# A change to a kernel

A Trainium2 kernel in Tile for eight cores. Each change is traced through the code before it is run; then its result is given, and at the end why.

## The inputs

From the reference program:

~~~python
kernel_name = 'mk_macaron_d1_jaxref_r8_df00b2'
~~~

The reference program's inputs, by name, type and shape, before any split over the cores:

~~~text
L0_attn_x: bfloat16 [4, 512, 128]
L0_attn_Wq: bfloat16 [128, 128]
L0_attn_Wk: bfloat16 [128, 128]
L0_attn_Wv: bfloat16 [128, 128]
L0_ffn_ln1_g: bfloat16 [128]
L0_ffn_ln1_b: bfloat16 [128]
L0_ffn_ln2_g: bfloat16 [128]
L0_ffn_ln2_b: bfloat16 [128]
L0_ffn_wq: bfloat16 [128, 128]
L0_ffn_bq: bfloat16 [128]
L0_ffn_wk: bfloat16 [128, 128]
L0_ffn_bk: bfloat16 [128]
L0_ffn_wv: bfloat16 [128, 128]
L0_ffn_bv: bfloat16 [128]
L0_ffn_wo: bfloat16 [128, 128]
L0_ffn_bo: bfloat16 [128]
L0_ffn_gate_w: bfloat16 [128, 8]
L0_ffn_gate_b: bfloat16 [8]
L0_ffn_w1: bfloat16 [8, 128, 512]
L0_ffn_b1: bfloat16 [8, 512]
L0_ffn_w2: bfloat16 [8, 512, 128]
L0_ffn_b2: bfloat16 [8, 128]
~~~

## The kernel

This version passes the check below. Parts that the changes do not touch are left out, as marked.

~~~python
import math
import concourse.bass as bass
from concourse import mybir
from concourse.libnrt import (
    TRN2_NUM_CORES_PER_NODE as NODE,
    PhysicalAddress,
    get_dma_mask_from_physical,
    logical_to_physical_core_id,
)
from concourse.kernels.custom_comms.operand import DstId, remote_transfer
F32 = mybir.dt.float32
F16 = mybir.dt.float16
BF = mybir.dt.bfloat16
I32 = mybir.dt.int32
U32 = mybir.dt.uint32
A = mybir.ActivationFunctionType
O = mybir.AluOpType
X = mybir.AxisListType.X
EPS = 1e-5
SH = 0.25
NEG = -30000.0
C1 = 35.0
RMAX, RMIN = 1e30, 1e-30
TINY = 1e-37
# ... lines 25 to 27 left out
NE = 8
E = mybir.EngineType
def input_shard_spec():
    return {}
def _arms(tc, engines):
    for arm in tc.SwitchCoreId(engines, n=2 * NODE):
        yield arm, arm.logical % 8
def _send(cc, arm, rank, sem, src, dst, n_eng):
    base = arm.logical - arm.logical % 8
    pd = logical_to_physical_core_id(base + rank, arm.node_id_4, trn_type="TRN2")
    m = get_dma_mask_from_physical(arm.pa.phys, pd)
    es = [e for e in range(16) if m >> e & 1][:n_eng]
    assert len(es) == n_eng
    pa = PhysicalAddress.from_phys(pd)
    cc.remote_dma_fused(
        [
            remote_transfer(
                dst_ids=[DstId(rid=pa.rid, pnc=pa.pnc)],
                dma_engine_mask=sum(1 << e for e in es),
                remote_sem=sem.sem,
                src=src,
                dst=dst,
            )
        ]
    )
QC = [0, 2]
PH = [[0, 1], [2, 3]]
class Kern:
    def __init__(self, tc, ins, out, cp, wp, ps_s, ps_m, ps_v):
        self.tc, self.nc, self.ins, self.out = tc, tc.nc, ins, out
        self.cp, self.wp, self.ps_s, self.ps_m, self.ps_v = cp, wp, ps_s, ps_m, ps_v
    def mps(self, shape, dt=F32):
        return self.ps_m.tile(shape, dt, tag="m", name="m")[:]
    def load(self):
        nc, tc, cp, ins = self.nc, self.tc, self.cp, self.ins
        p = lambda n: ins["L0_ffn_" + n]
        w = {n: cp.tile([128, 128], BF, name=n) for n in ("wk", "wq", "wv", "wo", "Wq", "Wk", "Wv")}
        self.w = w
        self.vb = cp.tile([128, 8], BF, name="vb")
        self.gw = cp.tile([128, 8], BF, name="gw")
        self.row = cp.tile([1, 128 + 8], BF, name="row")
        o = 0
        self.b1b = [cp.tile([128, 2048], BF, name=f"b1b{i}") for i in range(2)]
        self.b2n = cp.tile([8, 128], BF, name="b2n")
        self.bor, o = cp.tile([128, 128], BF, name="bor"), o + 128
        self.gbr = self.row[:, o : o + 8]
        self.w1 = [cp.tile([128, 4, 512], BF, name=f"w1{i}") for i in range(2)]
        self.w2 = cp.tile([128, 8, 4, 128], BF, name="w2")
# ... lines 76 to 78 left out
        S, G = nc.sync, nc.gpsimd
# ... lines 80 to 99 left out
        S.dma_start(out=self.gbr, in_=one(p("gate_b")[:]))
        S.dma_start(out=self.w2[:], in_=p("w2")[:, :, :].rearrange("e (p c) h -> p e c h", c=4))
        S.dma_start(out=self.b2n[:], in_=p("b2")[:, :])
        for n in ("Wq", "Wk", "Wv"):
            S.dma_start(out=w[n][:], in_=ins["L0_attn_" + n][:, :])
    def consts(self):
        nc, tc, cp = self.nc, self.tc, self.cp
        G, V = nc.gpsimd, nc.vector
        nc.scalar.preload_act_table_set("natural_log_exp_and_others")
        mk = cp.tile([128, 4, 4], F16, name="mk")
        G.memset(mk[:], 1.0)
        G.affine_select(out=mk[:], in_=mk[:], compare_op=O.is_ge, fill=0.0, base=0, pattern=[[-8, 4], [-32, 4]], channel_multiplier=1)
        G.affine_select(out=mk[:], in_=mk[:], compare_op=O.is_ge, fill=0.0, base=7, pattern=[[8, 4], [32, 4]], channel_multiplier=-1)
        self.ident = cp.tile([128, 128], F16, name="ident")
        G.memset(self.ident[:], 1.0)
        G.affine_select(out=self.ident[:], in_=self.ident[:], compare_op=O.is_equal, fill=0.0, base=0, pattern=[[-1, 128]], channel_multiplier=1)
        self.warm = cp.tile([128, 512], F16, name="warm")
        V.memset(self.warm[:], 0.0)
        self.eps = cp.tile([128, 2], F32, name="epst")
        V.memset(self.eps[:, 0:1], EPS)
        V.memset(self.eps[:, 1:2], EPS * EPS)
        self.mc1 = cp.tile([128, 1], F32, name="mc1")
        V.memset(self.mc1[:], -C1)
        self.mh2 = cp.tile([128, 4], F32, name="mh2")
        V.memset(self.mh2[:], -0.5)
        self.one1 = cp.tile([1, 128], F16, name="one1")
        V.memset(self.one1[:], 1.0)
        self.onesh = cp.tile([1, 128], F16, name="onesh")
        V.memset(self.onesh[:], 1.0 / (128.0 * SH))
        self.R = cp.tile([128, 68], F32, name="R")
        V.memset(self.R[:], 1.0)
        self.vaugp = [[cp.tile([128, 2, 8, 2, 9], F16, name=f"vaug{f}{c}") for c in range(2)] for f in range(2)]
        self.vaug = [[self.vaugp[f][c // 2][:, c % 2] for c in range(4)] for f in range(2)]
        self.vaug2p = [cp.tile([128, 2, 129], F16, name=f"vaug2{c}") for c in range(2)]
# ... lines 134 to 136 left out
        self.vec = cp.tile([128, 6], F32, name="vec")
        self.g1, self.b1, self.g2, self.b2, self.bq, self.bv = (self.vec[:, i : i + 1] for i in range(6))
        self.M = cp.tile([128, 16, 128], F16, name="M")
        self.mk = mk
    def masks(self, gs):
        for g in gs:
            self.nc.vector.tensor_copy(self.M[:, 4 * g : 4 * g + 4, :], self.mk[:, :, g].unsqueeze(2).to_broadcast([128, 4, 128]))
    def consts1(self):
        G = self.nc.gpsimd
        self.nc.vector.tensor_copy(self.vec[:, 0:2], self.vb[:, 0:2])
        G.tensor_copy(self.vec[:, 4:5], self.vb[:, 4:5])
    def consts2(self):
        nc, tc, cp = self.nc, self.tc, self.cp
        G, V = nc.gpsimd, nc.vector
        G.tensor_copy(self.vec[:, 2:4], self.vb[:, 2:4])
        self.identb = cp.tile([128, 128], BF, name="identb")
        G.tensor_copy(self.identb[:], self.ident[:])
        self.iot = cp.tile([128, 8], F32, name="iot")
        G.iota(self.iot[:], pattern=[[1, 8]], base=0, channel_multiplier=0, allow_small_or_imprecise_dtypes=True)
        self.mask0 = cp.tile([128, 2, 2, 128], F16, name="mask0")
        G.memset(self.mask0[:], 0.0)
        for i in range(2):
            G.affine_select(out=self.mask0[:, i, i, :], in_=self.mask0[:, i, i, :], compare_op=O.is_ge, fill=NEG, base=0, pattern=[[1, 128]], channel_multiplier=-1)
        for arm, r in _arms(tc, [mybir.EngineType.Pool]):
            h = r & 1
            G.memset(self.mask0[:, 0, 1, :], NEG if h else 0.0)
            G.memset(self.mask0[:, 1, 0, :], 0.0 if h else NEG)
        for c in range(4):
            G.memset(self.vaug2[c], 1.0)
            G.memset(self.vaug[1][c], 1.0)
    def fold_ln2(self):
        cp, nc = self.cp, self.nc
        d = cp.tile([128, 1], F32, name="dcol")
        nc.gpsimd.tensor_scalar(d[:], self.b2, 1.0 / SH, None, op0=O.mult)
        nc.gpsimd.tensor_tensor(d[:], d[:], self.g2, op=O.subtract)
        nc.gpsimd.tensor_scalar(d[:], d[:], 1.0 / 128.0, None, op0=O.mult)
        self.D = cp.tile([128, 128], F16, name="Dm")
        nc.gpsimd.tensor_scalar(self.D[:], self.ident[:], self.g2, d[:], op0=O.mult, op1=O.add)
    def fill(self, k):
        for _ in range(k):
            self.nc.tensor.matmul(self.spare, lhsT=self.warm[:, 0:128], rhs=self.warm[:, 0:128], start=False, stop=False, skip_group_check=True)
    def warm_up(self, k, last=False):
        for i in range(k):
            n = 512 if last and i == k - 1 else 160
            self.nc.tensor.matmul(self.Vb[:, 0:n], lhsT=self.warm[:, 0:128], rhs=self.warm[:, 0:n], start=True, stop=True, skip_group_check=True)
    def prep_attn2(self):
        nc, cp = self.nc, self.cp
        t = self.mps([128, 2, 128], BF)
        nc.tensor.transpose(t[:, 0, :], self.w["Wq"][:], self.identb[:])
        nc.tensor.transpose(t[:, 1, :], self.w["Wk"][:], self.identb[:])
        wt = cp.tile([128, 2, 128], BF, name="wqkT")
        nc.vector.tensor_copy(wt[:], t[:])
        yield
        a = self.mps([128, 128])
        nc.tensor.matmul(a[:], lhsT=wt[:, 0, :], rhs=wt[:, 1, :], start=True, stop=True)
        self.A2 = cp.tile([128, 128], F16, name="A2")
        nc.vector.tensor_scalar(self.A2[:], a[:], ISQ128, None, op0=O.mult)
    def prep_out(self):
        nc, cp = self.nc, self.cp
        b = self.mps([128, 128])
        nc.tensor.matmul(b[:], lhsT=self.vb[:, 5:6].to_broadcast([128, 128]), rhs=self.w["wo"][:], start=True, stop=True)
        self.bo2 = cp.tile([128, 128], F32, name="bo2")
        nc.vector.tensor_tensor(self.bo2[:], b[:], self.bor[:], op=O.add)
    def prep_moe(self):
        nc, cp = self.nc, self.cp
        self.W1 = [cp.tile([128, 512], F16, name=f"W1s{e}") for e in range(8)]
        self.GW = cp.tile([128, 8], F16, name="GWs")
        for e in range(8):
            c = self.mps([128, 512])
            nc.tensor.matmul(c[:], lhsT=self.D[:], rhs=self.w1[e // 4][:, e % 4, :], start=True, stop=True)
            nc.vector.scalar_tensor_tensor(self.W1[e][:], self.b1b[e // 4][:, e % 4 * 512 : e % 4 * 512 + 512], 1.0 / (128.0 * SH), c[:], op0=O.mult, op1=O.add)
            yield
            if e == 4:
# ... lines 210 to 217 left out
        yield
        self.a2 = self.prep_attn2()
        next(self.a2)
        yield
    def stats(self, mv, src, n=128):
        nc = self.nc
        st = self.wp.tile([128, 6], F32, tag="st", name="st", bufs=6)
        nc.vector.bn_stats(st[0:n], src)
        nc.vector.bn_aggr(mv, st[0:n])
    def rstd(self, out, var, n=128, k=1, double=False, act=True):
        nc = self.nc
        l = self.wp.tile([128, 4], F32, tag="ln", name="ln", bufs=8)[0:n, 0:k]
        if act:
            bias = self.eps[0:n, 1:2] if double else self.eps[0:n, 0:1]
            nc.scalar.activation(l, var, A.Ln, scale=1.0 + EPS if double else 1.0, bias=bias)
            nc.scalar.activation(out, l, A.Exp, scale=-0.5)
        else:
            if double:
                nc.vector.tensor_scalar(l, var, 1.0 + EPS, EPS * EPS, op0=O.mult, op1=O.add)
            else:
                nc.vector.tensor_scalar(l, var, EPS, None, op0=O.add)
            nc.gpsimd.tensor_tensor(out, l, self.mh2[0:n, 0:k], op=O.pow)
    def new_ffn(self, f, xs, qc, tag=""):
        cp = self.cp
        s = type("S", (), {})()
        s.f, s.xs, s.qc = f, xs, qc
        s.kTp = [cp.tile([128, 2, 128], F16, name=f"kT{tag}{f}{c}") for c in range(2)]
        s.kT = [s.kTp[c // 2][:, c % 2] for c in range(4)]
        s.Q = [cp.tile([128, 16, 128], F16, name=f"Q{tag}{f}{t}") for t in range(len(qc))]
        s.h0 = [cp.tile([128, 128], F32, name=f"h0{tag}{f}{t}") for t in range(len(qc))]
        s.tag = tag
        s.st, s.sums, s.ready = {}, {}, set()
        return s
    def front_mv(self, s, cs):
        k = len(cs)
        s.var = getattr(s, "var", {})
        mv = self.cp.tile([128, k, 2], F32, name=f"mvf{s.tag}{s.f}{cs[0]}")
        r = self.cp.tile([128, k], F32, name=f"rf{s.tag}{s.f}{cs[0]}")
        r0 = self.cp.tile([128, k], F32, name=f"r0f{s.tag}{s.f}{cs[0]}")
        for i, c in enumerate(cs):
            self.stats(mv[:, i, :], s.xs[c])
            s.var[c] = mv[:, i, 1:2]
            s.st[c] = (mv[:, i, 0:1], r[:, i : i + 1], r0[:, i : i + 1])
        s.sums[cs[0]] = mv, r, r0
    def front_rstd(self, s, cs, act):
        k = len(cs)
        mv, r, r0 = s.sums[cs[0]]
        self.rstd(r[:], mv[:, :, 1], k=k, double=True, act=act)
        self.rstd(r0[:], mv[:, :, 1], k=k, act=act)
    def front_stats(self, s, cs, act):
        self.front_mv(s, cs)
        self.front_rstd(s, cs, act)
    def front(self, s, c, act, between=None):
        nc, wp = self.nc, self.wp
        s.ready.add(c)
        x = s.xs[c]
        mu, r1, r0 = s.st[c]
        xn = wp.tile([128, 128], F16, tag="xnf", name="xnf", bufs=4)
        nc.vector.tensor_scalar(xn[:], x, mu, r1, op0=O.subtract, op1=O.mult)
        tp = self.mps([128, 128], F16)
        nc.tensor.transpose(tp[:], xn[:], self.ident[:])
        if between:
            between()
        hnT = wp.tile([128, 128], F16, tag="hnT", name="hnT", bufs=3)
        if act:
            nc.scalar.activation(hnT[:], tp[:], A.Identity, scale=self.g1, bias=self.b1)
        else:
            nc.vector.tensor_scalar(hnT[:], tp[:], self.g1, self.b1, op0=O.mult, op1=O.add)
        qt = s.qc.index(c) if c in s.qc else None
        n = 128 if qt is not None else 0
        kq = self.mps([128, 2, 128])
        if n:
# ... lines 290 to 293 left out
        if n:
            qb = wp.tile([128, 128], F16, tag="qb", name="qb")
            nc.vector.tensor_scalar(qb[:], kq[:, 0, 0:n], self.bq, ISQ8, op0=O.add, op1=O.mult)
        if act:
            nc.scalar.copy(s.kT[c], kq[:, 1, :])
        else:
            nc.vector.tensor_copy(s.kT[c], kq[:, 1, :])
        if n:
# ... lines 302 to 305 left out
        if n:
            nc.gpsimd.tensor_scalar(s.h0[qt][:], x[0:n], mu[0:n], r0[0:n], op0=O.subtract, op1=O.mult)
            self.plus_bo(s, qt)
        if n:
            self.heads(s, qt, qb, (2, 3))
    def scores(self, s, qt, c, gp):
        nc = self.nc
        S = self.ps_s.tile([128, 2, 512], F32, tag="S", name="S")
        for gg in range(2):
            h = 4 * (2 * gp + gg)
            nc.tensor.matmul(S[:, gg, :], lhsT=s.kT[c], rhs=s.Q[qt][:, h : h + 4, :].rearrange("p j q -> p (j q)"), start=True, stop=True)
        return S
    def exp(self, S):
        P = self.wp.tile([128, 8, 128], BF, tag="P", name="P", bufs=6)
        self.nc.scalar.activation(P[:].rearrange("p h q -> p (h q)"), S[:].rearrange("p g q -> p (g q)"), A.Exp, bias=self.mc1[:])
        return P
    def weigh(self, s, qt, c, gp, P):
        nc = self.nc
        va = self.vaug[s.f][c].rearrange("p a h e -> p a (h e)")
        for i in range(8):
            pr, hp = 4 * gp + i // 2, i % 2
            nc.tensor.matmul(self.pv[qt][:, pr, 9 * hp : 9 * hp + 9], lhsT=P[:, i, :], rhs=va[:, pr, 8 * hp : 8 * hp + 9], start=False, stop=False, skip_group_check=True)
    def stream(self, s, order, streams):
        S = []
        rest = list(order)
        def ahead(n):
            while len(S) < n and rest and rest[0][1] in s.ready:
                S.append(self.scores(s, *rest.pop(0)))
        if self.ahead:
            S, rest = self.ahead, rest[len(self.ahead) :]
        for i, st in enumerate(order):
            P = self.exp(S.pop(0))
            ahead(2)
            self.weigh(s, *st, P)
            streams(i)
            ahead(2)
    def tail(self, s, qt, dst):
        for _ in self.chain(s, qt, True):
            pass
        C = self.ch
        self.first_acc(C)
        C.acc = self.add_b2(self.mhT(C.g), C.acc)
        for e in range(8):
            m = self.mps([128, 4, 128])
            self.mid(m, e, C.xsT)
            C.acc = self.combine(e, self.down(e, self.relu(m, False))[:], C.g, C.acc, dst)
    def chain(self, s, qt, act):
        nc, wp = self.nc, self.wp
        pv = self.pv[qt % 2]
        c0 = s.f * 32 + qt % 2 * 16
        rec = self.R[:, c0 : c0 + 16].rearrange("p (a h) -> p a h", h=2)
        nc.vector.reciprocal(rec, pv[:, :, 8:10])
        on = wp.tile([128, 8, 2, 8], F16, tag="on", name="on")
        nc.vector.tensor_tensor(on[:], pv.rearrange("p a (h e) -> p a h e", h=2)[:, :, :, 0:8], rec.unsqueeze(3).to_broadcast([128, 8, 2, 8]), op=O.mult)
        yield
        tp = self.mps([128, 128], F16)
        nc.tensor.transpose(tp[:], on[:].rearrange("p a h d -> p (a h d)"), self.ident[:])
        oT = wp.tile([128, 128], F16, tag="oT", name="oT")
        nc.vector.tensor_copy(oT[:], tp[:])
        yield
        pr = self.mps([128, 128])
        nc.tensor.matmul(pr[:], lhsT=oT[:], rhs=self.w["wo"][:], start=True, stop=True)
        xff = wp.tile([128, 128], F32, tag="xff", name="xff")
        nc.vector.tensor_tensor(xff[:], pr[:], s.h0[qt][:], op=O.add)
        mv = wp.tile([128, 2], F32, tag="mv2", name="mv2")
        self.stats(mv[:], xff[:])
        r2 = wp.tile([128, 1], F32, tag="r2", name="r2")
        self.rstd(r2[:], mv[:, 1:2], act=act)
        yield
        xn2 = wp.tile([128, 128], F16, tag="xn2", name="xn2")
        nc.vector.tensor_scalar(xn2[:], xff[:], mv[:, 0:1], r2[:], op0=O.subtract, op1=O.mult)
        yield
        tp2 = self.mps([128, 128], F16)
        nc.tensor.transpose(tp2[:], xn2[:], self.ident[:])
        xsT = wp.tile([128, 128], F16, tag="xsT", name="xsT")
        nc.vector.tensor_scalar(xsT[:], tp2[:], SH, None, op0=O.add)
        yield
        g = self.onehot(self.gate(xsT))
        self.ch = type("C", (), dict(xsT=xsT, g=g, s=s, qt=qt, xff=xff))
    def first_acc(self, C):
        C.acc = self.base(C.s, C.qt, C.xff)[:]
    def new_pair(self):
        return self.ps_s.tile([128, 2, 4, 128], F32, tag="S", name="S")
    def head_experts(self, dst):
        C = self.ch
        yield
        C.m = {e: self.mps([128, 4, 128]) for e in range(2)}
        for e in range(2):
            self.mid(C.m[e], e, C.xsT)
        C.r0 = self.relu(C.m[0], False)
        self.first_acc(C)
        yield
        self.both(C, 2)
        yield
    def both(self, C, e):
        t = self.new_pair()
        for i in range(2):
            C.m[e + i] = t[:, i]
            self.mid(t[:, i], e + i, C.xsT)
    def down_over(self, C, e, mr):
        for c in range(4):
            self.nc.tensor.matmul(C.m[e][:, 0, :], lhsT=mr[:, c, :], rhs=self.w2[:, e, c, :], start=(c == 0), stop=(c == 3))
    def add(self, C, e, dst):
        C.acc = self.combine(e, C.m[e][:, 0, :], C.g, C.acc, dst)
    def together(self, C, s, dst, hooks=()):
        ch = self.chain(s, 1, True)
        go = lambda: next(ch, None)
        R = {0: C.r0}
        relu = lambda e, act=True: R.update({e: self.relu(C.m[e], act)})
        down = lambda e: self.down_over(C, e, R[e])
        add = lambda e: self.add(C, e, dst)
        add_y = lambda e: self.add_y(C, e, dst)
        go()
        for h in hooks[:1]:
            h()
        relu(1)
        down(0)
        self.both(C, 4)
        add(0)
        relu(2)
        relu(3)
        go()
        relu(4)
        relu(5)
        down(1)
        add(1)
        go()
        self.downs(C, 2, R)
        mhT = self.mhT(C.g)
        self.both(C, 6)
        relu(6)
        self.downs(C, 4, R)
        self.adds(C, 2, dst)
        go()
        relu(7)
        self.fill(4)
        add_y(4)
        go()
        add_y(5)
        if s.f == 0:
            self.nc.vector.memset(self.V, TINY)
        go()
        for h in hooks[1:]:
            h()
        N = self.ch
        N.m = {}
        self.both(N, 0)
        C.acc = self.add_b2(mhT, C.acc)
        self.both(N, 2)
        self.downs(C, 6, R)
        self.adds(C, 6, dst)
        self.first_acc(N)
        return N
    def downs(self, C, e, R):
        y = self.mps([128, 2, 128])
        for i in range(2):
            for c in range(4):
                self.nc.tensor.matmul(y[:, i, :], lhsT=R[e + i][:, c, :], rhs=self.w2[:, e + i, c, :], start=(c == 0), stop=(c == 3))
        C.y = {**getattr(C, "y", {}), e: y}
    def add_y(self, C, e, dst):
        C.acc = self.combine(e, C.y[e & 6][:, e & 1, :], C.g, C.acc, dst)
    def adds(self, C, e, dst):
        for i in range(2):
            self.add_y(C, e + i, dst)
    def mid(self, m, e, xsT):
        for c in range(4):
            self.nc.tensor.matmul(m[:, c, :], lhsT=self.W1[e][:, c::4], rhs=xsT[:], start=True, stop=True)
    def gate(self, xsT):
        lg = self.mps([128, 8])
        self.nc.tensor.matmul(lg[:], lhsT=xsT[:], rhs=self.GW[:], start=True, stop=True)
        return lg
    def onehot(self, lg):
        nc, wp = self.nc, self.wp
        lgs = wp.tile([128, 8], F32, tag="lgs", name="lgs")
        nc.vector.tensor_copy(lgs[:], lg)
        mx = wp.tile([128, 8], F32, tag="mx", name="mx")
        nc.vector.max(mx[:], lgs[:])
        ix = wp.tile([128, 8], U32, tag="ix", name="ix")
        nc.vector.max_index(ix[:], mx[:], lgs[:])
        ixf = wp.tile([128, 1], F32, tag="ixf", name="ixf")
        nc.gpsimd.tensor_copy(ixf[:], ix[:, 0:1])
        mh = wp.tile([128, 8], F32, tag="mh", name="mh")
        nc.gpsimd.tensor_scalar(mh[:], self.iot[:], ixf[:], 0.5, op0=O.is_equal, op1=O.mult)
        mh16 = wp.tile([128, 8], F16, tag="mh16", name="mh16")
        nc.gpsimd.tensor_copy(mh16[:], mh[:])
        return mh, mh16
    def base(self, s, qt, xff):
        base = self.wp.tile([128, 128], F32, tag="base", name="base")
        self.nc.vector.scalar_tensor_tensor(base[:], xff[:], 0.5, s.xs[s.qc[qt]], op0=O.mult, op1=O.add)
        return base
    def relu(self, m, on_act):
        mr = self.wp.tile([128, 4, 128], F16, tag="mr", name="mr", bufs=6)
        if on_act:
            self.nc.scalar.activation(mr[:], m, A.Relu)
        else:
            self.nc.vector.tensor_scalar(mr[:], m, 0.0, None, op0=O.max)
        return mr
    def down(self, e, mr):
        y = self.mps([128, 128])
        for c in range(4):
            self.nc.tensor.matmul(y[:], lhsT=mr[:, c, :], rhs=self.w2[:, e, c, :], start=(c == 0), stop=(c == 3))
        return y
    def combine(self, e, y, g, acc, dst):
        nxt = dst if e == 7 else self.wp.tile([128, 128], F32, tag="acc", name="acc", bufs=4)[:]
        self.nc.vector.scalar_tensor_tensor(nxt, y, g[0][:, e : e + 1], acc, op0=O.mult, op1=O.add)
        return nxt
    def mhT(self, g):
        mt = self.mps([8, 128], F16)
        self.nc.tensor.transpose(mt[:], g[1][:], self.ident[:])
        mhT = self.wp.tile([8, 128], F16, tag="mhT", name="mhT")
        self.nc.vector.tensor_copy(mhT[:], mt[:])
        return mhT
    def add_b2(self, mhT, acc):
        bs = self.mps([128, 128])
        self.nc.tensor.matmul(bs[:], lhsT=mhT[:], rhs=self.b2n[:], start=True, stop=True)
        a2 = self.wp.tile([128, 128], F32, tag="acc", name="acc", bufs=4)
        self.nc.vector.tensor_tensor(a2[:], bs[:], acc, op=O.add)
        return a2[:]
    def moe(self, C, dst, on_dve=()):
        R = {}
        def relus(e):
            for i in range(2):
                R[e + i] = self.relu(C.m[e + i], e not in on_dve)
        relus(0)
        relus(2)
        mhT = self.mhT(C.g)
        self.both(C, 4)
        self.downs(C, 0, R)
        yield
        self.adds(C, 0, dst)
        relus(4)
        self.both(C, 6)
        relus(6)
        C.acc = self.add_b2(mhT, C.acc)
        self.downs(C, 2, R)
        yield
        self.adds(C, 2, dst)
        self.downs(C, 4, R)
        yield
        self.add_y(C, 4, dst)
        self.downs(C, 6, R)
        yield
        self.add_y(C, 5, dst)
        yield
        self.adds(C, 6, dst)
    def sps(self, shape, dt=F32):
        t = self.ps_s.tile([128, 2, 512], F32, tag="S", name="S")
        n = math.prod(shape[1:])
        return (t[:, 0, 0:n] if dt == F32 else t[:, 0, 0 : n // 2].bitcast(dt)).rearrange("p (a b) -> p a b", a=shape[1])
    def attn2_x(self, ph, ps):
        nc, wp = self.nc, self.wp
        cs = PH[ph]
        mv = wp.tile([128, 2, 2], F32, tag="mv1", name="mv1")
        r = wp.tile([128, 2], F32, tag="r1", name="r1")
        for i, c in enumerate(cs):
            self.stats(mv[:, i, :], self.x1[c][:])
        self.rstd(r[:], mv[:, :, 1], k=2)
        tp = ps([128, 2, 128], F16)
        for i, c in enumerate(cs):
            xn = wp.tile([128, 128], F16, tag="xnf", name="xnf", bufs=4)
            nc.vector.tensor_scalar(xn[:], self.x1[c][:], mv[:, i, 0:1], r[:, i : i + 1], op0=O.subtract, op1=O.mult)
            nc.tensor.transpose(tp[:, i, :], xn[:], self.ident[:])
        nc.vector.tensor_copy(self.xTp[ph][:], tp)
    def attn2(self, ph, ps, wait):
        nc, wp = self.nc, self.wp
        cs = PH[ph]
        mv = wp.tile([128, 2, 2], F32, tag="mv1", name="mv1")
        r = wp.tile([128, 2], F32, tag="r1", name="r1")
        self.stats(mv[:, 0, :], self.x1[cs[0]][:])
        wait()
        yield
        self.stats(mv[:, 1, :], self.x1[cs[1]][:])
        self.rstd(r[:], mv[:, :, 1], k=2)
        yield
        xns = []
        for i, c in enumerate(cs):
            xn = wp.tile([128, 128], F16, tag="xnf", name="xnf", bufs=4)
            nc.vector.tensor_scalar(xn[:], self.x1[c][:], mv[:, i, 0:1], r[:, i : i + 1], op0=O.subtract, op1=O.mult)
            xns.append(xn)
        yield
        tp = ps([128, 2, 128], F16)
        for i in range(2):
            nc.tensor.transpose(tp[:, i, :], xns[i][:], self.ident[:])
        (nc.scalar.copy if ph else nc.vector.tensor_copy)(self.xTp[ph][:], tp)
        if ph == 0:
            S = [self.sps([128, 2, 256])]
        else:
            t = self.ps_s.tile([128, 2, 512], F32, tag="S", name="S")
            S = [t[:, i, :].rearrange("p (a b) -> p a b", a=2) for i in range(2)]
# ... lines 595 to 599 left out
        GT = wp.tile([128, 256], F16, tag="GT", name="GT")
# ... lines 601 to 605 left out
        P = wp.tile([128, 4, 256], BF, tag="P2", name="P2")
        for kp, Sp in zip(PH[: ph + 1], S):
            for i, k in enumerate(kp):
                nc.tensor.matmul(Sp[:, i, :], lhsT=self.xT[k], rhs=GT[:], start=Sp is not S[-1], stop=True, skip_group_check=True)
        (nc.scalar.copy if ph else nc.vector.tensor_copy)(self.vaug2p[ph][:, :, 0:128], v)
        yield
        nc.scalar.activation(P[:, 0 : 2 * ph + 2, :], S[0] if ph == 0 else t[:].rearrange("p c (a b) -> p (c a) b", a=2), A.Exp)
        yield
        o = self.mps([128, 2, 129])
# ... lines 615 to 619 left out
        for i, c in enumerate(cs):
            nc.vector.scalar_tensor_tensor(self.x2[c][:], o[:, i, 0:128], rec[:, i : i + 1], self.x1[c][:], op0=O.mult, op1=O.add)
        yield
    def front2(self, s, ph, act, act_k):
        nc, wp = self.nc, self.wp
# ... lines 625 to 634 left out
        h = wp.tile([128, 2, 128], F16, tag="hnTp", name="hnTp")
        if act:
            nc.scalar.activation(h[:], tp[:], A.Identity, scale=self.g1, bias=self.b1)
        else:
            nc.vector.tensor_scalar(h[:], tp[:], self.g1, self.b1, op0=O.mult, op1=O.add)
        yield
        yield from self.front_rest(s, ph, h, act_k)
    def norm(self, s, c):
        x = s.xs[c]
        mu, r1, r0 = s.st[c]
        xn = self.wp.tile([128, 128], F16, tag="xnf", name="xnf", bufs=4)
        self.nc.vector.tensor_scalar(xn[:], x, mu, r1, op0=O.subtract, op1=O.mult)
        return xn
    def first(self, s, qt):
        c = s.qc[qt]
        mu, r1, r0 = s.st[c]
        l = self.wp.tile([128, 1], F32, tag="l0", name="l0")
        self.nc.gpsimd.tensor_scalar(l[:], s.var[c], EPS, None, op0=O.add)
        self.nc.gpsimd.tensor_tensor(r0, l[:], self.mh2[:, 0:1], op=O.pow)
        self.nc.gpsimd.tensor_scalar(s.h0[qt][:], s.xs[c], mu, r0, op0=O.subtract, op1=O.mult)
    def plus_bo(self, s, qt):
        self.nc.gpsimd.tensor_tensor(s.h0[qt][:], s.h0[qt][:], self.bo2[:], op=O.add)
    def start(self, s, order):
        nc, wp = self.nc, self.wp
        V, T, S = nc.vector, nc.tensor, nc.scalar
# ... lines 660 to 670 left out
        h0 = wp.tile([128, 128], F16, tag="hnT", name="hnT", bufs=3)
# ... lines 672 to 680 left out
        qb = wp.tile([128, 128], F16, tag="qb", name="qb")
        V.tensor_scalar(qb[:], kq[1][:], self.bq, ISQ8, op0=O.add, op1=O.mult)
        tp = self.mps([128, 128], F16)
        T.transpose(tp[:], xn[:], self.ident[:])
        self.warm_up(3, True)
        h1 = wp.tile([128, 128], F16, tag="hnT", name="hnT", bufs=3)
# ... lines 687 to 694 left out
        self.ahead.append(self.scores(s, *order[1]))
        V.memset(self.V, TINY)
        xn = [self.norm(s, c) for c in (2, 3)]
        v = self.mps([128, 2, 128])
# ... lines 699 to 703 left out
        h = wp.tile([128, 2, 128], F16, tag="hnTp", name="hnTp")
        V.tensor_scalar(h[:], tp[:], self.g1, self.b1, op0=O.mult, op1=O.add)
        self.values(s, 0, v)
        self.rest = h
# ... lines 708 to 711 left out
    def values(self, s, ph, v, act=False):
        va = self.vaugp[s.f][ph][:].rearrange("p c a h e -> p (c a h) e")
        copy = self.nc.scalar.copy if act else self.nc.vector.tensor_copy
        copy(va[:, :, 0:8], v[:].rearrange("p c (a d) -> p (c a) d", d=8))
    def front_rest(self, s, ph, h, act):
        nc, wp = self.nc, self.wp
        qt = s.qc.index(PH[ph][0])
# ... lines 719 to 722 left out
        if act:
            nc.scalar.copy(s.kTp[ph][:], k)
        else:
            nc.vector.tensor_copy(s.kTp[ph][:], k)
        s.ready.update(PH[ph])
        qb = wp.tile([128, 128], F16, tag="qb", name="qb")
        nc.vector.tensor_scalar(qb[:], q[:], self.bq, ISQ8, op0=O.add, op1=O.mult)
        yield
        self.heads(s, qt, qb, (0, 1))
# ... lines 732 to 736 left out
        if qt == 0:
            yield
        else:
            self.heads(s, qt, qb, (2, 3))
        self.values(s, ph, v, act)
# ... lines 742 to 745 left out
    def heads(self, s, qt, qb, gs, pool=False):
        for g in gs:
            hs = slice(4 * g, 4 * g + 4)
            eng = self.nc.vector if (qt == 0 or s.tag) and not pool else self.nc.gpsimd
            eng.tensor_tensor(s.Q[qt][:, hs, :], qb[:].unsqueeze(1).to_broadcast([128, 4, 128]), self.M[:, hs, :], op=O.mult)
    def forward(self):
        nc, tc, cp = self.nc, self.tc, self.cp
        self.x1 = [cp.tile([128, 128], F32, name=f"x1{c}") for c in range(4)]
        self.x2 = [cp.tile([128, 128], F32, name=f"x2{c}") for c in range(4)]
        self.xTp = [cp.tile([128, 2, 128], F16, name=f"xT{c}") for c in range(2)]
        self.xT = [self.xTp[c // 2][:, c % 2] for c in range(4)]
        res = [cp.tile([128, 128], BF, name=f"res{t}") for t in range(2)]
        allr = [cp.tile([128, 8, 128], BF, name=f"allr{t}") for t in range(2)]
        bad = cp.tile([1, 1], F32, name="bad")
        allf = cp.tile([1, 8], F32, name="allf")
        self.xb = [cp.tile([128, 128], BF, name=f"xb{i}") for i in range(4)]
        x1 = self.x1
        xdst = [x1[1][:], x1[3][:]]
        self.Vb = self.ps_v.tile([128, 512], F32, name="V")
        self.V = self.Vb[:, 0:320].rearrange("p (t n) -> p t n", t=2)
        self.spare = self.Vb[:, 384:512]
        self.pv = [self.V[:, i, :].rearrange("p (a e) -> p a e", e=20) for i in range(2)]
        with tc.collective(replica_groups=[list(range(8))], shared_outs=xdst + [a[:] for a in allr] + [allf[:]], sems=5) as cc:
            def send1(qt):
                for arm, r in _arms(tc, [mybir.EngineType.Pool]):
                    _send(cc, arm, r ^ 1, cc.sems[qt], x1[QC[qt]][:], xdst[qt], 16)
            def flag_part():
                hi = cp.tile([128, 68], F32, name="f_hi")
                lo = cp.tile([128, 68], F32, name="f_lo")
                nc.gpsimd.tensor_scalar(hi[:], self.R[:], RMAX, None, op0=O.is_gt)
                nc.gpsimd.tensor_scalar(lo[:], self.R[:], RMIN, None, op0=O.is_lt)
                nc.gpsimd.tensor_tensor(hi[:], hi[:], lo[:], op=O.add)
                self.f_hi, self.f_lo = hi, lo
            def send_flag():
                hi, lo = self.f_hi, self.f_lo
                nc.vector.tensor_reduce(lo[:, 0:1], hi[:], axis=X, op=O.max)
                nc.gpsimd.tensor_reduce(bad[:], lo[:, 0:1], axis=mybir.AxisListType.XYZWC, op=O.max)
                for arm, r in _arms(tc, [mybir.EngineType.Pool]):
                    _send(cc, arm, 0, cc.sems[4], bad[:], allf[:, r : r + 1], 1)
            flag = cp.tile([1, 1], I32, name="flag")
            self.flag = flag
            def take_flags():
                for arm, r in _arms(tc, [mybir.EngineType.Pool]):
                    if r == 0:
                        cc.wait_inc(cc.sems[4], 8, acquire=[allf[:]])
                        nc.gpsimd.tensor_reduce(flag[:], allf[:], axis=mybir.AxisListType.XYZWC, op=O.max)
                    else:
                        nc.gpsimd.memset(flag[:], 0)
            def send2(qt):
                for arm, r in _arms(tc, [mybir.EngineType.Pool]):
                    _send(cc, arm, 0, cc.sems[2 + qt], res[qt][:], allr[qt][:, r, :], NE)
# ... lines 797 to 799 left out
            def wait1(qt):
                cc.wait_inc(cc.sems[qt], 16, acquire=[xdst[qt]])
            def chain_prep():
                for g in (self.front_rest(s1, 1, self.rest, False), self.prep_moe()):
                    yield from g
            def queue(*items):
                def run(i):
                    for at, g in items:
                        if i >= at:
                            next(g, None)
                return run
            def fills():
                for _ in range(2):
                    self.fill(3)
                    yield
            def then(*gens):
                for g in gens:
                    yield from g()
            order = [(t, c, gp) for t in range(2) for c in range(4) for gp in range(2)]
            ALL = {E.DVE, E.Activation, E.PE, E.Pool, E.SP}
            with tc.manual_schedule(engines=ALL):
                self.consts()
                self.load()
                self.warm_up(25)
                self.masks([0])
                self.start(s1, order)
            X1 = x1[QC[0]][:]
            MAN = {E.DVE, E.Activation, E.PE, E.Pool}
            with tc.manual_schedule(engines=MAN):
                self.stream(s1, order, queue((7, then(lambda: self.chain(s1, 0, False), lambda: self.head_experts(X1))), (0, chain_prep())))
                C1 = self.together(self.ch, s1, X1, (lambda: None, lambda: next(self.a2, None)))
            send1(0)
            with tc.manual_schedule(engines=MAN):
                a0 = self.attn2(0, self.mps, lambda: wait1(0))
                moe = self.moe(C1, x1[QC[1]][:])
                a1 = self.attn2(1, self.sps, lambda: wait1(1))
                f0 = self.front2(s2, 0, False, True)
                f1 = self.front2(s2, 1, False, False)
                def go(*gens):
                    for g in gens:
                        next(g, None)
                go(moe, a0, moe, a0, moe, moe, a0, moe, a0, moe, a0, a0)
                self.fill(8)
            send1(1)
            with tc.manual_schedule(engines=MAN):
                go(a0, a1)
                self.fill(8)
                go(a1, a0)
                self.fill(12)
                go(a1)
                self.fill(2)
                go(a1, f0)
                self.fill(8)
                go(a1, f0)
                self.fill(8)
                go(a1, a1, f0)
                self.fill(6)
                go(f0, f0, f0, a1)
                self.ahead = [self.scores(s2, *o) for o in order[:2]]
                self.stream(
                    s2,
                    order,
                    queue((0, f1), (0, f1), (0, f1), (0, fills()), (7, then(lambda: self.chain(s2, 0, False), lambda: self.head_experts(res[0][:])))),
                )
                C2 = self.together(self.ch, s2, res[0][:], (flag_part, send_flag))
            send2(0)
            with tc.manual_schedule(engines={E.PE, E.DVE, E.Activation, E.Pool}):
                moe = self.moe(C2, res[1][:])
                next(moe)
                take_flags()
                for _ in moe:
                    pass
            send2(1)
            for arm, r in _arms(tc, [mybir.EngineType.Pool, mybir.EngineType.SP]):
                if r == 0:
# ... lines 875 to 882 left out
    def safe_softmax(self, S, nk, m0, P):
        nc, wp = self.nc, self.wp
        m = wp.tile([128, 2], F32, tag="sm", name="sm")
        nc.vector.tensor_reduce(m[:, 0:m0], S, axis=X, op=O.max)
        n = wp.tile([128, 2], F32, tag="sn", name="sn")
        nc.vector.tensor_scalar(n[:, 0:m0], m[:, 0:m0], -1.0, None, op0=O.mult)
        for i in range(m0):
            nc.scalar.activation(P[:, i, :], S[:, i, :], A.Exp, bias=n[:, i : i + 1])
    def safe_T(self, P, nk):
        nc, wp = self.nc, self.wp
        t = self.mps([128, 4, 128], F16)
        for c in range(nk):
            nc.tensor.transpose(t[:, c, :], P[:, c * 128 : c * 128 + 128], self.ident[:])
        T = wp.tile([128, 4, 128], F16, tag="sT", name="sT")
        nc.vector.tensor_copy(T[:, 0:nk, :], t[:, 0:nk, :])
        return T
    def safe_ffn(self, s, dst, after):
        nc, wp = self.nc, self.wp
# ... lines 901 to 903 left out
        for qt in range(4):
            pv = self.pv[qt % 2]
            nc.vector.memset(self.V[:, qt % 2, :], 0.0)
            for pr in range(8):
                S = self.ps_s.tile([128, 2, 512], F32, tag="S", name="S")
# ... lines 909 to 911 left out
                P = wp.tile([128, 2, 512], F16, tag="sP", name="sP")
                self.safe_softmax(S[:], 512, 2, P)
                for hp in range(2):
                    T = self.safe_T(P[:, hp, :], 4)
                    for c in range(4):
                        va = self.vaug[s.f][c].rearrange("p a h e -> p a (h e)")
                        nc.tensor.matmul(pv[:, pr, 9 * hp : 9 * hp + 9], lhsT=T[:, c, :], rhs=va[:, pr, 8 * hp : 8 * hp + 9], start=False, stop=False, skip_group_check=True)
            self.tail(s, qt, dst(qt))
            after(qt)
    def safe(self):
        nc, tc, cp, wp = self.nc, self.tc, self.cp, self.wp
# ... lines 923 to 925 left out
        with tc.If(v != 0):
            mask = cp.tile([128, 128], F32, name="smask")
            nc.gpsimd.memset(mask[:], 0.0)
            nc.gpsimd.affine_select(out=mask[:], in_=mask[:], compare_op=O.is_ge, fill=NEG, base=0, pattern=[[-1, 128]], channel_multiplier=1)
            xs = [cp.tile([128, 128], BF, name=f"sx{c}") for c in rows]
            s1 = self.new_ffn(0, [t[:] for t in xs], rows, "s")
            s2 = self.new_ffn(1, [t[:] for t in self.x2], rows, "s")
            with tc.For_i(0, 4, 1) as b:
                for c in rows:
                    nc.sync.dma_start(out=xs[c][:], in_=xd[bass.ds(b, 1), c * 128 : c * 128 + 128, :].rearrange("b p f -> p (b f)"))
                self.safe_ffn(s1, lambda qt: self.x1[qt][:], lambda qt: None)
                for ph in range(2):
                    self.attn2_x(ph, self.mps)
                for c in rows:
# ... lines 940 to 944 left out
                    GT = wp.tile([128, 128], F16, tag="sG", name="sG")
                    nc.vector.tensor_copy(GT[:], g[:])
                    S = self.ps_s.tile([128, 2, 512], F32, tag="S", name="S")
                    for k in range(c + 1):
                        nc.tensor.matmul(S[:, 0, k * 128 : k * 128 + 128], lhsT=GT[:], rhs=self.xT[k], start=True, stop=True)
                    diag = S[:, 0, c * 128 : c * 128 + 128]
                    nc.vector.tensor_tensor(diag, diag, mask[:], op=O.add)
                    nk = 128 * (c + 1)
                    P = wp.tile([128, 2, 512], F16, tag="sP", name="sP")
                    self.safe_softmax(S[:, 0:1, 0:nk], nk, 1, P[:, 0:1, 0:nk])
                    T = self.safe_T(P[:, 0, :], c + 1)
# ... lines 956 to 958 left out
                    rec = wp.tile([128, 1], F32, tag="srec", name="srec")
                    nc.vector.reciprocal(rec[:], o[:, 128:129])
                    nc.vector.scalar_tensor_tensor(self.x2[c][:], o[:, 0:128], rec[:], self.x1[c][:], op0=O.mult, op1=O.add)
                ro = [wp.tile([128, 128], BF, tag="sro", name="sro", bufs=4) for _ in rows]
                self.safe_ffn(
# ... lines 964 to 967 left out
def kernel(tc, ins, outs):
    nc = tc.nc
    PS = bass.MemoryType.PSUM
    with (
        tc.tile_pool(name="cp", bufs=1) as cp,
        tc.tile_pool(name="wp", bufs=2) as wp,
        tc.tile_pool(name="ps_s", bufs=2, space=PS) as ps_s,
        tc.tile_pool(name="ps_m", bufs=3, space=PS) as ps_m,
        tc.tile_pool(name="ps_v", bufs=1, space=PS) as ps_v,
# ... lines 977 to 981 left out
~~~

## The check

Each version is built for the chip and then run in the instruction-level simulator with its race detector on. The run must end, and the outputs must be finite and agree with the reference within bounds. A version can fail by a data race, a semaphore race, a deadlock, NaN or inf, wrong values, a read of memory that it has not written, or a refusal by the build. The simulator fills memory that was never written with NaN and refuses most reads of bytes that still belong to an earlier tile. Tile gives a tile its slot at its first write; tiles of one tag take their slots in the order in which the code first writes them, while other ready work may be reordered; a deadlock over slots is found when the kernel is built. The race detector takes semaphore waits and drains, with what follows from them, as order. Queue order serves between TensorE's matmuls and transposes, except in the row-tile case below; on another engine it does not order a compute instruction's write after an earlier compute instruction's read, whatever the distance. It also counts as data races, when nothing orders them, two engines on one PSUM bank and 32-partition quadrant, reads included; two matmuls from different row tiles of one tiling mode into one bank and quadrant; and two Pool instructions in which different Q7 cores both read or both write the same 16 partitions, the cores being counted from each operand's start partition. A wait on an engine's compute instruction covers its earlier compute instructions. Most reads of SBUF or PSUM bytes last written under another tensor's name are refused, padding included.

## Change 1, to the kernel above

~~~diff
--- before.py
+++ after.py
@@ -344,7 +344,7 @@
             pass
         C = self.ch
         self.first_acc(C)
-        C.acc = self.add_b2(self.mhT(C.g), C.acc)
+        C.acc = self.add_b2(self.mhT(C.g), C.base)
         for e in range(8):
             m = self.mps([128, 4, 128])
             self.mid(m, e, C.xsT)
@@ -383,7 +383,8 @@
         g = self.onehot(self.gate(xsT))
         self.ch = type("C", (), dict(xsT=xsT, g=g, s=s, qt=qt, xff=xff))
     def first_acc(self, C):
-        C.acc = self.base(C.s, C.qt, C.xff)[:]
+        C.base = self.base(C.s, C.qt, C.xff)[:]
+        C.acc = None
     def new_pair(self):
         return self.ps_s.tile([128, 2, 4, 128], F32, tag="S", name="S")
     def head_experts(self, dst):
@@ -438,24 +439,41 @@
         self.adds(C, 2, dst)
         go()
         relu(7)
-        self.fill(4)
+        Y = [self.Vb[:, i * 128 : i * 128 + 128] for i in range(3)]
+        self.b2_rows(mhT, Y[0])
+        self.down_to(Y[1], 6, R[6])
         add_y(4)
         go()
         add_y(5)
-        if s.f == 0:
-            self.nc.vector.memset(self.V, TINY)
+        C.b2 = self.add_base(C, Y[0])
         go()
+        C.b2 = self.combine(6, Y[1], C.g, C.b2, None)
         for h in hooks[1:]:
             h()
         N = self.ch
         N.m = {}
         self.both(N, 0)
-        C.acc = self.add_b2(mhT, C.acc)
+        self.join(C)
+        self.down_to(Y[2], 7, R[7])
         self.both(N, 2)
-        self.downs(C, 6, R)
-        self.adds(C, 6, dst)
+        C.acc = self.combine(7, Y[2], C.g, C.acc, dst)
+        if s.f == 0:
+            self.nc.vector.memset(self.V, TINY)
         self.first_acc(N)
         return N
+    def down_to(self, y, e, mr):
+        for c in range(4):
+            self.nc.tensor.matmul(y, lhsT=mr[:, c, :], rhs=self.w2[:, e, c, :], start=(c == 0), stop=(c == 3))
+    def b2_rows(self, mhT, y):
+        self.nc.tensor.matmul(y, lhsT=mhT[:], rhs=self.b2n[:], start=True, stop=True)
+    def add_base(self, C, bs):
+        a = self.wp.tile([128, 128], F32, tag="acc", name="acc", bufs=6)
+        self.nc.vector.tensor_tensor(a[:], bs, C.base, op=O.add)
+        return a[:]
+    def join(self, C):
+        a = self.wp.tile([128, 128], F32, tag="acc", name="acc", bufs=6)
+        self.nc.vector.tensor_tensor(a[:], C.b2, C.acc, op=O.add)
+        C.acc = a[:]
     def downs(self, C, e, R):
         y = self.mps([128, 2, 128])
         for i in range(2):
@@ -506,8 +524,11 @@
             self.nc.tensor.matmul(y[:], lhsT=mr[:, c, :], rhs=self.w2[:, e, c, :], start=(c == 0), stop=(c == 3))
         return y
     def combine(self, e, y, g, acc, dst):
-        nxt = dst if e == 7 else self.wp.tile([128, 128], F32, tag="acc", name="acc", bufs=4)[:]
-        self.nc.vector.scalar_tensor_tensor(nxt, y, g[0][:, e : e + 1], acc, op0=O.mult, op1=O.add)
+        nxt = dst if e == 7 else self.wp.tile([128, 128], F32, tag="acc", name="acc", bufs=6)[:]
+        if acc is None:
+            self.nc.vector.tensor_scalar(nxt, y, g[0][:, e : e + 1], None, op0=O.mult)
+        else:
+            self.nc.vector.scalar_tensor_tensor(nxt, y, g[0][:, e : e + 1], acc, op0=O.mult, op1=O.add)
         return nxt
     def mhT(self, g):
         mt = self.mps([8, 128], F16)
@@ -518,36 +539,53 @@
     def add_b2(self, mhT, acc):
         bs = self.mps([128, 128])
         self.nc.tensor.matmul(bs[:], lhsT=mhT[:], rhs=self.b2n[:], start=True, stop=True)
-        a2 = self.wp.tile([128, 128], F32, tag="acc", name="acc", bufs=4)
+        a2 = self.wp.tile([128, 128], F32, tag="acc", name="acc", bufs=6)
         self.nc.vector.tensor_tensor(a2[:], bs[:], acc, op=O.add)
         return a2[:]
     def moe(self, C, dst, on_dve=()):
-        R = {}
-        def relus(e):
-            for i in range(2):
-                R[e + i] = self.relu(C.m[e + i], e not in on_dve)
-        relus(0)
-        relus(2)
+        R, Y = {}, {}
+        def relu(*es):
+            for e in es:
+                R[e] = self.relu(C.m[e], e not in on_dve)
+        def down(e):
+            Y[e] = self.mps([128, 128])
+            self.down_to(Y[e][:], e, R[e])
+        def add(e):
+            C.acc = self.combine(e, Y[e][:], C.g, C.acc, dst)
+        def add_b(e):
+            C.b2 = self.combine(e, Y[e][:], C.g, C.b2, None)
+        relu(0, 1, 2, 3)
+        down(0)
+        add(0)
+        self.both(C, 4)
+        down(1)
+        add(1)
         mhT = self.mhT(C.g)
-        self.both(C, 4)
-        self.downs(C, 0, R)
-        yield
-        self.adds(C, 0, dst)
-        relus(4)
+        yield
+        relu(4, 5)
+        down(2)
+        add(2)
         self.both(C, 6)
-        relus(6)
-        C.acc = self.add_b2(mhT, C.acc)
-        self.downs(C, 2, R)
-        yield
-        self.adds(C, 2, dst)
-        self.downs(C, 4, R)
-        yield
-        self.add_y(C, 4, dst)
-        self.downs(C, 6, R)
-        yield
-        self.add_y(C, 5, dst)
-        yield
-        self.adds(C, 6, dst)
+        relu(6, 7)
+        yield
+        bs = self.mps([128, 128])
+        self.b2_rows(mhT, bs[:])
+        down(3)
+        C.b2 = self.add_base(C, bs[:])
+        add_b(3)
+        yield
+        down(4)
+        add(4)
+        yield
+        down(5)
+        add_b(5)
+        yield
+        down(6)
+        add(6)
+        self.join(C)
+        yield
+        down(7)
+        add(7)
     def sps(self, shape, dt=F32):
         t = self.ps_s.tile([128, 2, 512], F32, tag="S", name="S")
         n = math.prod(shape[1:])
~~~

### Trace

1. The hunks, in order:
- `tail`: `add_b2` takes `C.base` instead of `C.acc`.
- `first_acc`: keeps the tag "base" tile as `C.base` and sets `C.acc = None`.
- `together`: drops `fill(4)`, the call of `add_b2`, and `downs(C, 6, R)` with its adds. It puts three [128,128] results into `self.Vb` (columns 0:128, 128:256, 256:384) and moves the `TINY` memset to the end.
- New helpers: `down_to`, `b2_rows`, `add_base`, `join` (tag "acc", bufs 6).
- `combine`: a `tensor_scalar` form for `acc is None`; "acc" goes from 4 to 6 slots. `add_b2`: the same bufs change.
- `moe`: rewritten with one "m" PSUM tile per expert, two chains `C.acc` and `C.b2`, and new yields.

2. `tail`. `self.first_acc(C)` sets `C.base`, then `add_b2` adds it, so `C.acc` is a real tile before expert 0. The eight combines run from there, and e == 7 writes `dst`. This closes.

3. `combine` with None. In `together`, `add(0)` meets `C.acc = None` from `head_experts`, so `tensor_scalar(nxt, y, g[0][:, 0:1], None, op0=O.mult)` runs: one PSUM input, an F32 [128,1] scalar in SBUF, an F32 SBUF output. The Trainium skill allows VectorE one tensor input from PSUM and does not count pointer scalars. It is legal. `add_base` has one PSUM input (`bs`) and one SBUF input; `join` has two SBUF inputs starting at partition 0.

4. The "acc" slots in `together`: add 0..5 take slots 0..5, `add_base` slot 0 (last read by add 1), combine 6 slot 1, `join` slot 2. Each reused slot has had its reader issued earlier. The growth is 1 KiB per partition, two slots of 512 bytes.

5. Does `C.base` living longer upset tag "base" with bufs 2? C1 takes slot 0 and N slot 1, at the end of `together`. C1's base is read by `add_base` before that. The next C takes slot 0 in the second layer, after that read. No cycle appears.

6. Does `Vb` still hold attention sums when Y[0] is written? `chain(s, 1, True)` reads `pv[1]` (columns 160:320) in its first segment, at the first `go()`. `pv[0]` was read by the earlier chain. `b2_rows` comes after the fourth `go()`, and Tile's tracking gives the PE its wait. These reads are covered.

7. The written bits of that bank. Y[0] with `start=True` clears the bank's bits and sets 0:128; Y[1] clears and sets 128:256; Y[2] clears and sets 256:384. Each group of four matmuls has no other matmul between its members, so none loses its partial sum, and finished data stays. The Trainium skill says `first_mm` clears bits, not data.

8. Can the next layer's `weigh` go wrong? Its matmuls use `start=False`. Columns 0:256 have clear bits, so the first write overwrites and later ones add. Columns 256:320 have set bits and add to `TINY`. Within a pair, hp 0 writes columns 0..8 and hp 1 writes 9..17, disjoint. The sums agree to within 1e-37. The memset of 0:320 comes after `combine(7, Y[2], ...)` on the same engine, with Tile's dependency on that read. `fill` uses columns 384:512 with zero operands. No fault here.

9. The "m" tiles in the tail of `together`: downs 2, mhT, downs 4, tp2, lg, then the hook's tile, over three slots. The mhT copy and adds 2, 3 are issued before tp2, and add_y 4, 5 before the hook's tile. `both(N, 0)` and `both(N, 2)` follow the relus of 4..7. No wait cycle.

10. The chain in `together` needs six calls: five yields plus the end, which sets `self.ch`. The calls of `go()` remain six, so `N = self.ch` is the new one.

11. `moe` arithmetic. Chain one: experts 0, 1, 2, 4, 6. Chain two: base plus b2, then 3 and 5. `join` adds them, and expert 7 goes to `dst`. Every expert is counted once, provided every segment runs.

12. Do all segments run? Old yields: after downs 0, downs 2, downs 4, downs 6 and add_y 5. That is five yields and six segments, the last holding `self.adds(C, 6, dst)`. New yields: after `mhT`; after `relu(6, 7)`; after `add_b(3)`; after `add(4)`; after `add_b(5)`; after `self.join(C)`. That is six yields and seven segments, the last being `down(7)` and `add(7)`.

13. The callers. The first is `go(moe, a0, moe, a0, moe, moe, a0, moe, a0, moe, a0, a0)`, with moe at positions 1, 3, 5, 6, 8 and 10: six calls. This line is not in the diff. The old generator ended its sixth segment there; the new one stops at the yield after `join`. The later `go` lists name only a0, a1, f0, and `moe` is then rebound to `self.moe(C2, res[1][:])`. So `down(7)` and `add(7)` of the first layer are never emitted. The second caller runs `for _ in moe`, which drains all segments.

14. What is missing then? `dst` was `x1[QC[1]][:]`, the tile x1[2]. `combine` writes it only for e == 7. The collective receives into x1[1] and x1[3], and the other printed writer of x1[2] is `safe_ffn(s1, lambda qt: self.x1[qt][:], ...)`, in the `tc.If` of `safe`. Before it, `send1(1)` sends `x1[QC[qt]][:]` with qt = 1, and `attn2(1, ...)` takes `self.stats(mv[:, 0, :], self.x1[cs[0]][:])` with cs = [2, 3]. Both read x1[2] before any write. A tile has no slot until its first write, so these reads touch a tile never filled.

15. Forecast. The Vb reuse, the likeliest-looking danger, closes by steps 6 to 8. The certain fault is step 13: six calls for seven segments, met on every schedule, with x1[2] read by the send and the second attention while unwritten. It should appear as a read of never-written memory, reported by the build or the simulator; NaN downstream is the less likely label, since the read itself comes first.

Verdict before the run: it reads memory that it has not written, or goes out of bounds (chance of passing: 3 in 100).

### Result

The version read memory that it had not written, or went out of bounds.

~~~text
concourse.bass_interp.WorkerFailure: Worker process crashed during simulation: 1 (exit code 1)
Worker 1 raised RuntimeError: Attempt to read data for sbuf tensor x12_111 (id: 8) accessed memory that's uninitialized
~~~

## Trying a fix

Step 13 found this fault. Worker 1's message names `x12_111`: `name=f"x1{c}"` with c = 2, so x1[2], unwritten because six `moe` calls leave segment seven unrun. The repair must run `down(7)` and `add(7)` before `send1(1)`. A call after both closing `a0` calls keeps every yield.

~~~diff
--- before.py
+++ after.py
@@ -877,5 +877,5 @@
                     for g in gens:
                         next(g, None)
-                go(moe, a0, moe, a0, moe, moe, a0, moe, a0, moe, a0, a0)
+                go(moe, a0, moe, a0, moe, moe, a0, moe, a0, moe, a0, a0, moe)
                 self.fill(8)
             send1(1)
~~~

Seven calls now match seven segments, so `combine` with e == 7 writes x1[2] before the send and `attn2(1, ...)` read it. The added call takes one more "m" tile of three, read at once by `add(7)`. Placed last, it likely meets no open "m" tile of `a0`. The left-out lines of `attn2` and the unchecked second layer, with its reused `Vb` bank, remain the risk. Chance of passing: 85 in 100.

The patched version passed the check.

The run confirms that expert 7 is now emitted before x1[2] is read, and that the second layer and the slots hold in the simulator; the patched version was not run on a chip. The patch cures the fault and keeps all of the change. It sets `down(7)` behind two more segments of `a0` in the order of issue; placing it directly after the sixth `moe` is another place. That no "m" tile of `a0` is open there was a guess at left-out lines.

## Why change 1 failed

The deciding rule comes from the code: each `next` on a generator runs one segment, up to the next `yield`, and what stands behind the last `yield` reached is never emitted. Before the change, six calls met six segments, and the sixth held `self.adds(C, 6, dst)`, which wrote `dst`. The refusal of unwritten bytes comes from the message, which does not name the reader; likely it is the send. On a chip (not run) the same code would send and use bytes that the kernel had not computed, so a chip is harmed too.

The trace in hindsight. The forecast was right, by the right cause. Steps 12 and 13 decided it, and the recount agrees. Step 14 named the tile that the message names.

Step 5 is false in "C1 takes slot 0 and N slot 1": `C1 = self.together(...)` returns N, so C1 is N and holds slot 1; slot 0 belongs to the head chain's C. Slot 1's base is read later, by the first layer's `moe`. No cycle follows from this.

The patched version keeps the `Vb` reuse and the "acc" slots of steps 4 and 6 to 8, and it passes, so those doubts are settled for the simulator only.

To carry over. When a generator that is stepped by hand gains or loses a `yield`, recount its segments against the `next` calls of every caller, those outside the diff included, and see what the last segment writes.
